# A change to a kernel

A Trainium2 kernel in raw Bass. Each change is traced through the code before it is run; then its result is given, and at the end why.

## The inputs

From the reference program:

~~~python
kernel_name = 'mk_decoder_postln_d4_seqx_r4_3a42c5'
~~~

The reference program's inputs, by name, type and shape:

~~~text
x: float32 [2, 1024, 256]
ctx_768: float32 [2, 154, 192]
mask_BxS2_bk0: bool [2, 154]
L0_attn_keys: float32 [4, 512, 256]
L0_attn_values: float32 [4, 512, 256]
L0_attn_attn_mask: bool [4, 512]
L0_attn_mu_r: float32 [256]
L0_attn_mu_k: float32 [256]
L0_attn_mu_v: float32 [256]
L0_attn_mu_g: float32 [256]
L0_attn_mu_a: float32 [256]
L0_attn_mu_d: float32 [256]
L0_attn_dA: float32 [256, 64]
L0_attn_dB: float32 [64, 256]
L0_attn_db: float32 [256]
L0_attn_aA: float32 [256, 64]
L0_attn_aB: float32 [64, 256]
L0_attn_ab: float32 [256]
L0_attn_gA: float32 [256, 64]
L0_attn_gB: float32 [64, 256]
L0_attn_rW1: float32 [256, 307]
L0_attn_rb1: float32 [307]
L0_attn_rW2: float32 [307, 256]
L0_attn_rb2: float32 [256]
L0_attn_kW1: float32 [256, 307]
L0_attn_kb1: float32 [307]
L0_attn_kW2: float32 [307, 256]
L0_attn_kb2: float32 [256]
L0_attn_vW1: float32 [256, 307]
L0_attn_vb1: float32 [307]
L0_attn_vW2: float32 [307, 256]
L0_attn_vb2: float32 [256]
L0_attn_oW1: float32 [256, 307]
L0_attn_ob1: float32 [307]
L0_attn_oW2: float32 [307, 256]
L0_attn_ob2: float32 [256]
L0_attn_rem_mult: float32 [256]
L0_attn_iclr_mix: float32 [256]
L0_attn_bonus_mult: float32 [256]
L0_attn_ln_g: float32 [256]
L0_attn_ln_b: float32 [256]
L0_xattn_wq: float32 [256, 256]
L0_xattn_bq: float32 [256]
L0_xattn_wk: float32 [192, 256]
L0_xattn_bk: float32 [256]
L0_xattn_wv: float32 [192, 256]
L0_xattn_bv: float32 [256]
L0_xattn_wo: float32 [256, 256]
L0_xattn_bo: float32 [256]
L0_ffn_rms_weight: float32 [256]
L0_ffn_gate_w: float32 [8, 256]
L0_ffn_w1: float32 [8, 896, 256]
L0_ffn_w2: float32 [8, 256, 896]
L0_ffn_w3: float32 [8, 896, 256]
L1_attn_Wq: float32 [256, 256]
L1_attn_Wkv: float32 [256, 512]
L1_attn_q_g: float32 [16]
L1_attn_q_b: float32 [16]
L1_attn_k_g: float32 [16]
L1_attn_k_b: float32 [16]
L1_attn_Wwin: float32 [256, 32]
L1_attn_bwin: float32 [32]
L1_attn_Wout: float32 [256, 256]
L1_xattn_Wq: float32 [256, 256]
L1_xattn_bq: float32 [256]
L1_xattn_Wk: float32 [192, 256]
L1_xattn_bk: float32 [256]
L1_xattn_Wv: float32 [192, 256]
L1_xattn_bv: float32 [256]
L1_xattn_Wo: float32 [256, 256]
L1_xattn_bo: float32 [256]
L1_ffn_w1: float32 [1024, 256]
L1_ffn_b1: float32 [1024]
L1_ffn_w2: float32 [256, 1024]
L1_ffn_b2: float32 [256]
L2_attn_q_w: float32 [256, 256]
L2_attn_kv_w: float32 [32, 256]
L2_attn_proj_w: float32 [256, 256]
L2_attn_proj_b: float32 [256]
L2_xattn_Wq: float32 [256, 256]
L2_xattn_bq: float32 [256]
L2_xattn_Wk: float32 [192, 256]
L2_xattn_bk: float32 [256]
L2_xattn_Wv: float32 [192, 256]
L2_xattn_bv: float32 [256]
L2_ffn_rW1: float32 [256, 1024]
L2_ffn_rb1: float32 [1024]
L2_ffn_rW2: float32 [1024, 1024]
L2_ffn_rb2: float32 [1024]
L2_ffn_rW3: float32 [1024, 8]
L2_ffn_rb3: float32 [8]
L2_ffn_eW1: float32 [8, 256, 1024]
L2_ffn_eb1: float32 [8, 1024]
L2_ffn_eW2: float32 [8, 1024, 256]
L2_ffn_eb2: float32 [8, 256]
L3_attn_Wq: float32 [256, 256]
L3_attn_Wkv: float32 [128, 256]
L3_attn_Wproj: float32 [256, 256]
L3_xattn_ln_x_g: float32 [192]
L3_xattn_ln_x_b: float32 [192]
L3_xattn_ln_l_g: float32 [256]
L3_xattn_ln_l_b: float32 [256]
L3_xattn_qn_g: float32 [64]
L3_xattn_kn_g: float32 [64]
L3_xattn_Wq: float32 [256, 256]
L3_xattn_Wkv: float32 [512, 192]
L3_xattn_Wlkv: float32 [512, 256]
L3_xattn_Wo: float32 [256, 256]
L3_xattn_bo: float32 [256]
L3_ffn_W1: float32 [1024, 256]
L3_ffn_b1: float32 [1024]
L3_ffn_W2: float32 [256, 1024]
L3_ffn_b2: float32 [256]
~~~

## The kernel

This version passes the check below. Parts that the changes do not touch are left out, as marked.

~~~python
from contextlib import ExitStack, contextmanager
import numpy as np
import concourse.bass as bass
from concourse import mybir
F32 = mybir.dt.float32
BF16 = mybir.dt.bfloat16
I32 = mybir.dt.int32
ALU = mybir.AluOpType
ACT = mybir.ActivationFunctionType
AX = mybir.AxisListType
P = 128
B, T, C = 2, 1024, 256
N = B * T
CH = C // P
TC = 512
NTC = N // TC
TT = N // P
TTB = T // P
H, D = 16, 16
HC = P // D
SK, CK = 154, 192
ts = bass.ts
# ... lines 23 to 56 left out
    def __init__(self, sem, credit=CREDIT):
        self.sem, self.credit = sem, credit
    def start(self, e):
        e.sem_inc(self.sem, self.credit)
    def wait(self, e, n):
        e.wait_ge(self.sem, n + self.credit)
# ... lines 63 to 66 left out
def load_constants(k):
    nc = k.nc
    landed = nc.alloc_semaphore("constants_landed")
# ... lines 70 to 80 left out
def normalise(k, name, units, group, eps=None, square_scale=1.0, floor=None, centre=False, gain=None, bias=None, post=None):
    nc = k.nc
    U = len(units)
# ... lines 84 to 86 left out
    with k.sublayer(name) as (sb, sem):
        mean_ready, centred, squared_a, squared_v, summed, rooted, set_up, step, spread_out, applied = (sem(n) for n in (
            "mean_ready", "centred", "squared_a", "squared_v", "summed", "rooted", "set_up", "step", "spread_out", "applied"))
        parts_max = max(len(parts) for parts in units)
        sq, root, eps_col = sb("sq", [P, U, parts_max, TC]), sb("root", [P, TC]), sb("eps", [P, 1])
        by_act = [centre or u % 2 == 0 for u in range(U)]
        count = lambda u, act: sum(by_act[:u + 1]) if act else u + 1 - sum(by_act[:u + 1])
        with nc.Block() as block:
            @block.tensor
            def _(pe):
# ... lines 97 to 103 left out
                for u, parts in enumerate(units):
                    pe.wait_ge(squared_a if by_act[u] else squared_v, count(u, by_act[u]))
# ... lines 106 to 115 left out
            def _(dve):
# ... lines 117 to 132 left out
                if floor is not None:
                    dve.tensor_scalar(root[:], root[:], floor[1], None, floor[0]).then_inc(set_up, 1)
                    dve.wait_ge(set_up, 1 if eps is None else 2)
# ... lines 136 to 151 left out
            def _(act):
# ... lines 153 to 163 left out
                act.activation(root[:], total, ACT.Sqrt, bias=0.0 if eps is None else eps_col[:, 0:1], scale=square_scale).then_inc(rooted, 1)
# ... lines 165 to 174 left out
def project(k, name, src, weights, ksizes, msizes, finish, engine, tokens=N, per_chunk=1, chunk=TC, loads=()):
    nc = k.nc
    M = len(msizes)
    banks = M * (8 // M) if M <= 4 else M
# ... lines 179 to 183 left out
    banks = unroll * M
    with k.sublayer(name) as (sb, sem):
        product, taken, landed, own = sem("product"), sem("taken"), sem("landed"), sem("own")
        with nc.Block() as block:
# ... lines 188 to 193 left out
            def _(pe):
                if loads:
                    pe.wait_ge(landed, 16 * len(loads))
                with pe.Fori(0, steps // unroll) as i:
                    for u in range(unroll):
                        for m, msz in enumerate(msizes):
                            bank = k.ps[u * M + m]
                            pe.wait_ge(taken, i * banks + (u * M + m + 1))
                            for kc, ksz in enumerate(ksizes):
                                mm = pe.matmul(bank[:msz, :chunk], weights(kc, m), src(kc, ds((i * unroll + u) * chunk, chunk)),
                                               start=kc == 0, stop=kc == len(ksizes) - 1)
                            mm.then_inc(product, 1)
            def epilogue(e):
                if loads:
                    e.wait_ge(landed, 16 * len(loads))
                e.sem_inc(taken, banks)
                with e.Fori(0, steps // unroll) as i:
                    for u in range(unroll):
                        for m, msz in enumerate(msizes):
                            e.wait_ge(product, i * banks + (u * M + m + 1))
                            finish(e, m, k.ps[u * M + m][:msz, :chunk], ds((i * unroll + u) * chunk, chunk)).then_inc(taken, 1)
            {"vector": block.vector, "scalar": block.scalar}[engine](epilogue)
def diagonal(view, first, blocks, width):
    (ps, pn), (hs, _), (cs, _) = view.ap
    return bass.AP(view.tensor, view.offset + first * hs, [[ps, pn], [hs + width * cs, blocks], [cs, width]])
def attention(k, name, queries, kT, nkeys, values, store, heads, dim, bound=None, mask=None, pack=None, stage_values=None,
              act_banks=(), tile0=0, ntiles=TTB):
    nc = k.nc
    hpc = max(1, heads // CH)
    per = 2 ** (512 // nkeys).bit_length() // 2 if heads == H else 1
    wide = -(-nkeys // 512)
    G = heads // per
    full, left = nkeys // P, nkeys % P
    nT = {1: 4, 3: 1}[wide]
    region = [k.psum[:, wide * b:wide * (b + 1), :].rearrange("p b n -> p (b n)") for b in range(2)]
    t_bank = [k.ps[2 * wide + b] for b in range(nT)]
    if wide == 1:
        o_bank, r_bank, i_bank = k.ps[6][:, 0:C], k.ps[7][:, 0:C], k.ps[7][:, C:C + P]
    else:
        o_bank, r_bank, i_bank = k.ps[7][:, 0:C], k.ps[7][:, C:2 * C], k.ps[7][:, C:C + P]
    sets = []
    if heads == H:
        for q in range(0, heads, 4):
            banks = [[(h, j, P) for h in range(q, q + 4)] for j in range(full)]
            if left:
                banks.append([(None, q // 4, P)])
            sets.append((list(range(q, q + 4)), banks))
    else:
        for h in range(heads):
            banks = [[(h, j, P) for j in range(a, min(a + 4, full))] for a in range(0, full, 4)]
            banks.append([(h, full, left)])
            sets.append(([h], banks))
    NS = len(sets)
    first_bank = [sum(len(b) for _, b in sets[:s]) for s in range(NS + 1)]
    TB = first_bank[-1]
    by_act = [n in act_banks for n in range(TB)]
    taken_before = lambda n, act: sum(1 for m in range(n) if by_act[m] == act)
    NV, NA = taken_before(TB, False), taken_before(TB, True)
    pieces_max = max(sum(len(b) for b in banks) for _, banks in sets)
    half = lambda u, g: (u * G + g) % 2
    with k.sublayer(name) as (sb, sem):
        stage = sb("stage", [P, 2, CH, hpc, P])
        headmask = sb("headmask", [P, hpc, P]) if hpc > 1 else None
        clamped = sb("clamped", [P, 2, per, nkeys]) if bound else None
# ... lines 258 to 260 left out
        prob = sb("prob", [P, 2, heads, nkeys])
        rest = sb("rest", [P, 2, NS, 4, 32]) if pack else None
        unit = sb("unit", [P, left]) if pack else None
        probT = sb("probT", [P, 2, pieces_max, P])
        names = ("q_staged", "s_ready", "s_ok", "s_max", "p_ready", "rest_ready", "t_ready", "taken_v", "taken_a", "pv_ready",
                 "inv_ready", "i_ready", "invT_ready", "r_ready", "scale_ready", "stored", "v_staged")
        (q_staged, s_ready, s_ok, s_max, p_ready, rest_ready, t_ready, taken_v, taken_a, pv_ready,
         inv_ready, i_ready, invT_ready, r_ready, scale_ready, stored, v_staged) = (Signal(sem(n)) for n in names)
        landed = sem("landed")
        def wait_taken(e, t, n):
            m = n % TB
            if by_act[m]:
                taken_a.wait(e, t * NA + n // TB * NA + taken_before(m + 1, True))
            else:
                taken_v.wait(e, t * NV + n // TB * NV + taken_before(m + 1, False))
        def take_bank(e, copy, t, s, n, banks, at):
            t_ready.wait(e, t * TB + n + 1)
            pv_ready.wait(e, t * NS + s - 1)
            rows = banks[0][2]
            return copy(probT[:rows, s % 2, at:at + len(banks), :], t_bank[n % nT][:rows, :len(banks) * P].rearrange("p (b q) -> p b q", q=P))
        def pipelined(e, lead, step):
            lead(0, 0)
            with e.Fori(0, ntiles // 2 - 1) as i:
                for u in range(2):
                    step(i * 2 + u, u, False)
            step(ntiles - 2, 0, False)
            step(ntiles - 1, 1, True)
        with nc.Block() as block:
# ... lines 289 to 296 left out
            def _(pool):
# ... lines 298 to 301 left out
                def stage_queries(t, u):
                    s_ready.wait(pool, (t - 1) * G)
                    for c in range(CH):
                        q = queries[:, c, ds((t + tile0) * P, P)]
                        if headmask is not None:
                            pool.tensor_tensor(stage[:, u, c], q.unsqueeze(1).broadcast_to([P, hpc, P]), headmask[:],
                                               ALU.mult).then_inc(q_staged.sem, 1)
                        else:
                            pool.tensor_copy(stage[:, u, c, 0, :], q).then_inc(q_staged.sem, 1)
                def gather_rest(t, u, s):
                    p_ready.wait(pool, t * G + -(-(4 * s + 4) // per))
                    pv_ready.wait(pool, (t - 1) * NS)
                    pool.tensor_tensor(rest[:, u, s, :, 0:left], prob[:, u, 4 * s:4 * s + 4, P:], unit[:].unsqueeze(1).broadcast_to([P, 4, left]), ALU.mult).then_inc(rest_ready.sem, 1)
                if pack:
                    pool.memset(unit[:], 1.0).then_inc(rest_ready.sem, 1)
                    pool.memset(rest[:], 0.0).then_inc(rest_ready.sem, 1)
                    rest_ready.wait(pool, 2)
                def step(t, u, last):
                    if not last:
                        stage_queries(t + 1, 1 - u)
                    if stage_values:
                        pv_ready.wait(pool, (t - 1) * NS)
                        stage_values(pool, t, u).then_inc(v_staged.sem, 1)
                    if pack:
                        for s in range(NS):
                            gather_rest(t, u, s)
                pipelined(pool, stage_queries, step)
            @block.tensor
            def _(pe):
# ... lines 331 to 356 stand in the diff
                            rest_ready.wait(pe, 2 + t * NS + s + 1)
                        for x, (h, j, rows) in enumerate(bank):
# ... lines 359 to 383 stand in the diff
                    pe.transpose(i_bank[:heads, :], inv[:], k.ident[:]).then_inc(i_ready.sem, 1)
                def spread_inv(t):
                    invT_ready.wait(pe, t + 1)
# ... lines 387 to 410 stand in the diff
                taken_a.start(act)
                scale_ready.start(act)
                def exponentials(t, u, g):
                    s_max.wait(act, t * G + g + 1)
                    pv_ready.wait(act, (t - 1) * NS)
                    for h in range(g * per, (g + 1) * per):
                        src = clamped[:, half(u, g), h % per, :] if bound else region[half(u, g)][:, (h % per) * nkeys:(h % per + 1) * nkeys]
                        a = act.activation(prob[:, u, h, :], src, ACT.Exp, bias=negmax[:, u, h:h + 1], accum_out=rowsum[:, u, h:h + 1])
                    a.then_inc(p_ready.sem, 1)
                def step(t, u, last):
                    g = 0
                    for s in range(NS):
                        while not last and g < -(-G * (s + 1) // NS):
                            exponentials(t + 1, 1 - u, g)
                            g += 1
                        at = 0
                        for b, bank in enumerate(sets[s][1]):
                            n = first_bank[s] + b
                            if by_act[n]:
                                take_bank(act, act.copy, t, s, n, bank, at).then_inc(taken_a.sem, 1)
                            at += len(bank)
                        if s == min(1, NS - 1) and wide == 1:
                            take_scale(t)
                    if wide > 1:
                        take_scale(t)
                def take_scale(t):
                    r_ready.wait(act, t + 1)
                    stored.wait(act, t)
                    act.copy(scale[:], r_bank.rearrange("p (c q) -> p c q", c=CH)).then_inc(scale_ready.sem, 1)
                pipelined(act, lambda t, u: [exponentials(t, u, g) for g in range(G)], step)
            @block.vector
            def _(dve):
                for x in (s_ok, s_max, taken_v, inv_ready, invT_ready, stored):
                    x.start(dve)
                def maxima(t, u, g):
                    s_ready.wait(dve, t * G + g + 1)
                    hs = slice(g * per, (g + 1) * per)
                    src = region[half(u, g)][:, :per * nkeys].rearrange("p (h n) -> p h n", h=per)
                    if bound:
                        p_ready.wait(dve, t * G + g - 1)
                        dve.tensor_scalar(clamped[:, half(u, g)], src, bound, -bound, ALU.min, ALU.max).then_inc(s_ok.sem, 1)
                        s_ok.wait(dve, t * G + g + 1)
                        src = clamped[:, half(u, g)]
                    dve.tensor_reduce(negmax[:, u, hs], src, AX.X, ALU.max, negate=True).then_inc(s_max.sem, 1)
                def step(t, u, last):
                    p_ready.wait(dve, t * G + G)
                    i_ready.wait(dve, t)
                    dve.reciprocal(inv[:], rowsum[:, u]).then_inc(inv_ready.sem, 1)
                    g = 0
                    for s in range(NS):
                        while not last and g < -(-G * (s + 1) // NS):
                            maxima(t + 1, 1 - u, g)
                            g += 1
                        if s == 0 and wide == 1:
                            take_inv(t)
                        at = 0
                        for b, bank in enumerate(sets[s][1]):
                            n = first_bank[s] + b
                            if not by_act[n]:
                                take_bank(dve, dve.tensor_copy, t, s, n, bank, at).then_inc(taken_v.sem, 1)
                            at += len(bank)
                    if wide > 1:
                        take_inv(t)
                    pv_ready.wait(dve, (t + 1) * NS)
                    scale_ready.wait(dve, t + 1)
                    store(dve, ds((t + tile0) * P, P), o_bank.rearrange("p (c q) -> p c q", c=CH), scale[:]).then_inc(stored.sem, 1)
                def take_inv(t):
                    i_ready.wait(dve, t + 1)
                    r_ready.wait(dve, t)
                    dve.tensor_copy(invT[:], i_bank[:heads, :]).then_inc(invT_ready.sem, 1)
                pipelined(dve, lambda t, u: [maxima(t, u, g) for g in range(G)], step)
def context_kv(k, name, Wk, Wv, bk, bv, kT, v, rest=None):
    nc = k.nc
    rows = [P, CK - P]
    kch = [(0, P), (P, SK - P)]
    with k.sublayer(name) as (sb, sem):
        ctx = sb("ctx", [P, 2, B * SK])
        wk, wv = sb("wk", [P, 2, C]), sb("wv", [P, 2, C])
        bk_col, bv_row = sb("bk", [P, CH]), sb("bv", [1, C])
        again = sb("again", [P, 2, B, 4, 32])
        landed, product, again_ready = sem("landed"), sem("product"), sem("again_ready")
        with nc.Block() as block:
            @block.sync
            def _(sp):
                for dst, src in ((ctx, k.inp["ctx"]), (wk, Wk), (wv, Wv)):
                    sp.dma_start(dst[:, 0, :], src[0:P, :]).then_inc(landed, 16)
                    sp.dma_start(dst[:CK - P, 1, :], src[P:CK, :]).then_inc(landed, 16)
# ... lines 498 to 500 left out
            def _(pe):
                pe.wait_ge(landed, 16 * 8)
                for m in range(CH):
                    for c in range(2):
                        mm = pe.matmul(k.ps[m][:, :B * SK], wk[:rows[c], c, ts(m, P)], ctx[:rows[c], c, :], start=c == 0, stop=c == 1)
                    mm.then_inc(product, 1)
                for b in range(B):
                    for j, (k0, kn) in enumerate(kch):
# ... lines 509 to 511 left out
                        pe.matmul(o, k.ones_row[:, :kn], bv_row[:], start=False, stop=True).then_inc(product, 1)
                if rest is not None:
                    pe.wait_ge(again_ready, 5)
                    for b in range(B):
# ... lines 516 to 518 left out
                        pe.matmul(o, k.ones_row[:, :P], bv_row[:], start=False, stop=True).then_inc(product, 1)
            @block.vector
            def _(dve):
                dve.memset(again[:], 0.0).then_inc(again_ready, 1)
                dve.wait_ge(landed, 16 * 8)
                if rest is not None:
                    dve.wait_ge(again_ready, 1)
                    for c in range(2):
                        for b in range(B):
                            tail = ctx[:rows[c], c, b * SK + P:(b + 1) * SK]
                            dve.tensor_copy(again[:rows[c], c, b, :, 0:SK - P], tail.unsqueeze(1).broadcast_to([rows[c], 4, SK - P])).then_inc(again_ready, 1)
                for m in range(CH):
                    dve.wait_ge(product, m + 1)
                    dve.tensor_scalar(kT[:, m, :], k.ps[m][:, :B * SK], bk_col[:, m:m + 1], None, ALU.add)
                for b in range(B):
                    for j, (k0, kn) in enumerate(kch):
                        dve.wait_ge(product, CH + 2 * b + j + 1)
                        dve.tensor_copy(v[:kn, j, b, :], k.ps[2 + 2 * b + j][:kn, :C])
                if rest is not None:
                    for b in range(B):
                        dve.wait_ge(product, CH + 2 * B + b + 1)
# ... lines 540 to 555 left out
def cross_attention_16(k, name, w, clamp=None):
    nc = k.nc
    with ExitStack() as st:
        def sb(n, shape):
            return st.enter_context(nc.sbuf_tensor(f"{name}_{n}", shape, F32))
        kT, v, rest = sb("kT", [P, CH, B * SK]), sb("v", [P, 2, B, C]), sb("rest", [P, B, C])
# ... lines 562 to 579 left out
def rope(k, name, x, cos, sin, rotate):
    nc = k.nc
    units = [(c, t) for c in range(CH) for t in range(NTC)]
    with k.sublayer(name) as (sb, sem):
# ... lines 584 to 586 left out
        with nc.Block() as block:
# ... lines 588 to 592 left out
            def _(dve):
                for u, (c, t) in enumerate(units):
                    at = ts(t % (T // TC), TC)
                    part = x[:, c, ts(t, TC)]
                    dve.wait_ge(turned, u + 1)
                    dve.tensor_tensor(s[:, u, :], k.ps[u], sin[:, at], ALU.mult).then_inc(by_sin, 1)
                    dve.tensor_tensor(part, part, cos[:, at], ALU.mult).then_inc(by_cos, 1)
# ... lines 600 to 602 left out
def token_major(k, name, src, weights, width, store, bias=None, tiles=TT):
    nc = k.nc
    per = max(1, min(512 // width, 4))
    with k.sublayer(name) as (sb, sem):
        product, taken = sem("product"), sem("taken")
        with nc.Block() as block:
            @block.tensor
            def _(pe):
                for t in range(tiles):
# ... lines 612 to 617 left out
                    mm.then_inc(product, 1)
            @block.vector
            def _(dve):
                for t in range(tiles):
                    dve.wait_ge(product, t + 1)
# ... lines 623 to 647 left out
def block_window_attention(k):
    w = lambda n: k.inp[f"L2_attn_{n}"]
    with ExitStack() as st:
# ... lines 651 to 654 left out
        qT, kT, v = sb("qT", [P, CH, N]), sb("kT", [P, N]), sb("v", [P, TT * D])
        wkv, wk8, mask = sb("wkv", [P, CH, 2 * D]), sb("wk8", [P, CH, HC, D]), sb("mask", [P, P])
# ... lines 657 to 666 left out
        def stage_values(pool, t, u):
# ... lines 668 to 670 left out
        attention(k, "L2a_a", qT, lambda c, t: kT[:, ts(t, P)], P, lambda h, j, u: v_head[:, u, h, :],
                  lambda e, tok, sums, scale: e.tensor_tensor(qT[:, :, tok], sums, scale, ALU.mult), H, D,
                  mask=lambda pe, out, t: pe.matmul(out, identb[:], maskb[:].unsqueeze(1).broadcast_to([P, 4, P]), start=True, stop=False, skip_group_check=True),
                  stage_values=stage_values, ntiles=TT)
        square_projection(k, "L2a_o", w("proj_w"), qT, k.zT, w("proj_b"), residual=k.xT)
    layernorm(k, "L2a_ln")
def single_head_cross(k):
    w = lambda n: k.inp[f"L2_xattn_{n}"]
    with ExitStack() as st:
        def sb(n, shape):
            return st.enter_context(k.nc.sbuf_tensor(f"L2x_{n}", shape, F32))
        qT, kT, v = sb("qT", [P, CH, N]), sb("kT", [P, CH, B * SK]), sb("v", [P, 2, B, C])
# ... lines 683 to 690 left out
WIN = 2 * P
KV, REP = 4, 4
def sliding_attention(k):
    w = lambda n: k.inp[f"L3_attn_{n}"]
    with ExitStack() as st:
# ... lines 696 to 700 left out
        identb = st.enter_context(k.nc.sbuf_tensor("L3a_identb", [P, P], BF16))
        maskb = st.enter_context(k.nc.sbuf_tensor("L3a_maskb", [P, TTB * WIN], BF16))
        wkv = sb("wkv", [P, CH, 2 * KV * D])
        with ExitStack() as inner:
            def tmp(n, shape):
                return inner.enter_context(k.nc.sbuf_tensor(f"L3a_{n}", shape, F32))
            mask = tmp("mask", [P, TTB, WIN])
            kT, wk4 = tmp("kT", [P, CH, N]), tmp("wk4", [P, CH, KV, REP, D])
# ... lines 709 to 732 left out
        for b in range(B):
            def stage_values(pool, t, u):
# ... lines 735 to 741 left out
            attention(k, f"L3a_a{b}", qT, lambda c, t: kpad[:, c, b, ds(t * P, WIN)], WIN, lambda h, j, u: v_head[:, u, j, h, :],
                      lambda e, tok, sums, scale: e.tensor_tensor(qT[:, :, tok], sums, scale, ALU.mult), H, D,
                      mask=lambda pe, out, t: pe.matmul(out, identb[:], maskb[:, ds(t * WIN, WIN)].unsqueeze(1).broadcast_to([P, 2, WIN]), start=True,
                                                        stop=False, skip_group_check=True),
                      stage_values=stage_values, act_banks=(1, 4), tile0=b * TTB)
        square_projection(k, "L3a_o", w("Wproj"), qT, k.zT, residual=k.xT)
    layernorm(k, "L3a_ln")
def more_constants():
    p, t = np.arange(P), np.arange(T)
    f = np.float32
    block = np.where((p[:, None] // 64) == (p[None, :] // 64), 0.0, -1e30).astype(f)
    key = np.arange(WIN)[None, :] - P
    seen = (key <= p[:, None]) & (key > p[:, None] - P)
    window = np.stack([np.where(seen & (key + j * P >= 0), 0.0, -1e30) for j in range(TTB)], 1).reshape(P, -1).astype(f)
    theta = (f(1.0) / f(10000.0) ** (np.arange(0, D, 2, dtype=f) / f(D))).astype(f)
    freqs = np.outer(t.astype(f), theta).astype(f)
    cos, sin = np.cos(freqs).T[p % (D // 2)], np.sin(freqs).T[p % (D // 2)]
    rotate = np.zeros((P, P), f)
    for m in range(P):
        rotate[m + D // 2 if m % D < D // 2 else m - D // 2, m] = -1.0 if m % D < D // 2 else 1.0
    f32 = lambda v: np.asarray(v, f)
    moe = {
        "c_iota8": f32(np.broadcast_to(np.arange(8), (P, 8))), "c_iota160": f32(np.broadcast_to(np.arange(160), (P, 160))),
        "c_slot_col": f32(np.stack([p, p + P], 1)), "c_before": f32(p[:, None] < p[None, :]), "c_ones": np.ones((P, P), f),
    }
    moe |= {"c_rel": f32(np.broadcast_to(np.abs(np.arange(17) - 8), (P, 17))), "c_pick": f32(p[:, None] // D == np.arange(HC)[None, :]),
            "c_half_mask": np.repeat(f32(p[:, None] // 64 == np.arange(2)[None, :]), P, axis=1),
            "c_value_mask": f32(np.broadcast_to((p[None, :] // D == np.arange(HC)[:, None]).reshape(1, -1), (P, HC * P))),
            "c_half_value_mask": f32(np.broadcast_to((p[None, :] // 64 == np.arange(2)[:, None]).reshape(1, -1), (P, 2 * P))),
            "c_rest_mask": f32((4 * np.arange(4)[None, :, None] + p[:, None, None] // 32) % HC == (p // D)[None, None, :]).reshape(P, -1),
            "c_spread16": f32(np.arange(C)[None, :] // D == np.arange(H)[:, None]),
            "c_spread4": f32(np.arange(C)[None, :] // 64 == np.arange(4)[:, None]),
            "c_spread1": np.ones((1, C), f),
            "c_spread": f32(p[:, None, None, None] == np.arange(8)[None, None, :, None] * H + np.arange(CH)[None, :, None, None] * HC
# ... lines 776 to 782 stand in the diff
    MH = len(hidden)
    nb = {0: 4, 3: 3, 1: 2}[MH % 4]
    with k.sublayer(name) as (sb, sem):
        h = sb("h", [P, 2, MH, TC])
        pre_ready, h_ready, out_ready, out_taken = (Signal(sem(n)) for n in ("pre_ready", "h_ready", "out_ready", "out_taken"))
        with nc.Block() as block:
            @block.tensor
            def _(pe):
                pre_ready.start(pe)
                out_ready.start(pe)
                with pe.Fori(0, NTC // 2) as i:
                    for u in range(2):
                        tok = ds((i * 2 + u) * TC, TC)
                        for m, msz in enumerate(hidden):
                            n = u * MH + m
                            h_ready.wait(pe, i * 2 * MH + n + 1 - nb)
                            for c in range(CH):
                                mm = pe.matmul(k.ps[n % nb][:msz, :], w1(c, m), src(c, tok), start=c == 0, stop=c == CH - 1)
                            mm.then_inc(pre_ready.sem, 1)
                        h_ready.wait(pe, i * 2 * MH + (u + 1) * MH)
                        for o in range(CH):
                            out_taken.wait(pe, i * 4 + 2 * u + o + 1 - 4)
                            for m, msz in enumerate(hidden):
# ... lines 806 to 829 left out
        summed, spread, step = sem("summed"), sem("spread"), sem("step")
# ... lines 831 to 846 left out
        step = sem("step")
# ... lines 848 to 874 left out
def bitlinear_ffn(k):
    nc = k.nc
    w = lambda n: k.inp[f"L1_ffn_{n}"]
    with ExitStack() as st:
# ... lines 879 to 892 left out
        with k.sublayer("L1f") as (sb, sem):
            stage = sb("stage", [P, CH, P])
# ... lines 895 to 901 left out
            staged, x_turned, eps_set, sq_ready, sd_ready, vstep, q_ready, q_turned, qT_ready, product, pre_ready, gelu_ready, y_ready, y_turned, y_taken = (
# ... lines 903 to 906 left out
            with nc.Block() as block:
                @block.gpsimd
                def _(pool):
                    staged.start(pool)
                    with pool.Fori(0, TT) as i:
                        x_turned.wait(pool, i)
                        pool.tensor_copy(stage[:], k.xT[:, :, ts(i, P)]).then_inc(staged.sem, 1)
                @block.tensor
                def _(pe):
                    for s in (x_turned, q_turned, product, y_turned):
                        s.start(pe)
                    with pe.Fori(0, TT) as i:
# ... lines 919 to 930 left out
                        mm.then_inc(product.sem, 1)
# ... lines 932 to 938 left out
                        mm.then_inc(product.sem, 1)
# ... lines 940 to 961 left out
                def _(dve):
# ... lines 963 to 979 left out
                    with dve.Fori(0, TT) as i:
# ... lines 981 to 983 left out
                        product.wait(dve, 2 * i + 1)
# ... lines 985 to 989 left out
                        product.wait(dve, 2 * i + 2)
# ... lines 991 to 994 left out
def context_layernorm(k, ctx, gain, bias):
    nc = k.nc
    rows, n = [P, CK - P], B * SK
    with k.sublayer("L3x_ctxln") as (sb, sem):
        mean = sb("mean", [P, P])
        sq, rs, eps_col = sb("sq", [P, 2, n]), sb("rs", [P, n]), sb("eps", [P, 1])
        landed, ready, step, squared, rooted = sem("landed"), sem("ready"), sem("step"), sem("squared"), sem("rooted")
        with nc.Block() as block:
            @block.sync
            def _(sp):
                sp.dma_start(mean[:], k.inp["c_mean192"]).then_inc(landed, 16)
# ... lines 1006 to 1016 left out
            def _(dve):
                dve.memset(eps_col[:], 1e-5).then_inc(step, 1)
                dve.wait_ge(ready, 1)
                for c in range(2):
                    dve.tensor_tensor(ctx[:rows[c], c, :], ctx[:rows[c], c, :], k.ps[0][:rows[c], :n], ALU.subtract).then_inc(step, 1)
# ... lines 1022 to 1024 left out
                for c in range(2):
                    dve.tensor_tensor(ctx[:rows[c], c, :], ctx[:rows[c], c, :], rs[:rows[c], :], ALU.mult).then_inc(step, 1)
# ... lines 1027 to 1030 left out
            def _(act):
                act.wait_ge(step, 3)
                for c in range(2):
                    act.activation(sq[:rows[c], c, :], ctx[:rows[c], c, :], ACT.Square).then_inc(squared, 1)
                act.wait_ge(ready, 2)
                act.activation(rs[:], k.ps[1][:, :n], ACT.Sqrt, bias=eps_col[:, 0:1]).then_inc(rooted, 1)
def perceiver_attention(k):
# ... lines 1038 to 1040 left out
    NK = T + SK
    rows = [P, CK - P]
    kch = [(0, P), (P, SK - P)]
    with ExitStack() as st:
        def sb(n, shape, dt=F32):
            return st.enter_context(k.nc.sbuf_tensor(f"L3x_{n}", shape, dt))
        qT, kT, v = sb("qT", [P, CH, N]), sb("kT", [P, CH, B, NK]), sb("v", [P, B, TTB + 2, C])
        maskb, ones_b = sb("maskb", [1, B, SK], BF16), sb("ones_b", [1, P], BF16)
        with ExitStack() as inner:
# ... lines 1050 to 1076 left out
            with k.sublayer("L3x_ckv") as (_, sem):
                product = sem("product")
                with nc.Block() as block:
                    @block.tensor
                    def _(pe):
                        for m in range(CH):
                            for c in range(2):
                                mm = pe.matmul(k.ps[m][:, :B * SK], wkv[:rows[c], c, ts(m, P)], ctx[:rows[c], c, :], start=c == 0, stop=c == 1)
                            mm.then_inc(product, 1)
                        for b in range(B):
                            for j, (k0, kn) in enumerate(kch):
# ... lines 1088 to 1090 left out
                                mm.then_inc(product, 1)
                    @block.vector
                    def _(dve):
                        for m in range(CH):
                            dve.wait_ge(product, m + 1)
                            dve.tensor_copy(kT[:, m, :, T:], k.ps[m][:, :B * SK].rearrange("p (b n) -> p b n", b=B))
                        for b in range(B):
                            for j, (k0, kn) in enumerate(kch):
                                dve.wait_ge(product, CH + 2 * b + j + 1)
# ... lines 1100 to 1107 left out
        for b in range(B):
# ... lines 1109 to 1112 left out
            attention(k, f"L3x_a{b}", qT, lambda c, t: kT[:, c, b, :], NK, lambda h, j, u: v_head[:(P if j <= TTB else SK - P), j, h, :],
                      lambda e, tok, sums, scale: e.tensor_tensor(qT[:, :, tok], sums, scale, ALU.mult), NH, DH,
                      mask=lambda pe, out, t: pe.matmul(out[:, T:], ones_b[:], maskb[:, b, :], start=True, stop=False, skip_group_check=True),
# ... lines 1116 to 1118 left out
NE = 8
def top_two(k, name, logits, first, second, scores):
    nc = k.nc
    with k.sublayer(name) as (sb, sem):
# ... lines 1123 to 1126 left out
        step, landed, exp_ready = sem("step"), sem("landed"), sem("exp_ready")
        spread = lambda v: v.unsqueeze(2).broadcast_to([P, TT, NE])
        with nc.Block() as block:
# ... lines 1130 to 1133 left out
            def _(act):
                act.wait_ge(step, 2)
                act.activation(scores[:], scores[:], ACT.Exp).then_inc(exp_ready, 1)
# ... lines 1137 to 1159 left out
def expert_rows(k, name, by_token, rows_dram):
    nc = k.nc
    with k.sublayer(name) as (sb, sem):
        rows = sb("rows", [NE, N])
        turned, copied, stored = sem("turned"), sem("copied"), sem("stored")
        with nc.Block() as block:
# ... lines 1166 to 1172 left out
            def _(dve):
                for q in range(TT // 4):
                    dve.wait_ge(turned, q + 1)
                    dve.tensor_copy(rows[:, ts(q, 4 * P)], k.ps[q][:NE, :]).then_inc(copied, 1)
# ... lines 1177 to 1183 left out
def moe_top2(k):
# ... lines 1185 to 1187 left out
    with ExitStack() as st:
# ... lines 1189 to 1191 left out
        with ExitStack() as inner:
# ... lines 1193 to 1195 left out
            logits, scores, share = tmp("logits", [P, TT, NE]), tmp("scores", [P, TT, NE]), tmp("share", [P, TT, NE])
# ... lines 1197 to 1203 left out
                step = sem("step")
# ... lines 1205 to 1299 left out
def router(k, logits):
    nc = k.nc
    w = lambda n: k.inp[f"L2_ffn_{n}"]
    with k.sublayer("L2r") as (sb, sem):
# ... lines 1304 to 1307 left out
        product, relu_ready, gate_ready, gate_taken = (Signal(sem(n)) for n in ("product", "relu_ready", "gate_ready", "gate_taken"))
# ... lines 1309 to 1354 left out
def capacity_moe(k):
# ... lines 1356 to 1359 left out
    with ExitStack() as st:
# ... lines 1361 to 1364 left out
        with ExitStack() as inner:
            def tmp(n, shape):
                return inner.enter_context(k.nc.sbuf_tensor(f"L2f_{n}", shape, F32))
            logits, scores, second = tmp("logits", [P, TT, NE]), tmp("scores", [P, TT, NE]), tmp("second", [P, TT, NE])
# ... lines 1369 to 1373 left out
                step, counted, turned, taken = sem("step"), sem("counted"), sem("turned"), sem("taken")
# ... lines 1375 to 1524 left out
        step = sem("step")
# ... lines 1526 to 1536 left out
TAPS = 17
# ... lines 1538 to 1541 left out
def local_attention(k):
    nc = k.nc
    w = lambda n: k.inp[f"L1_attn_{n}"]
    with ExitStack() as st:
# ... lines 1546 to 1550 left out
        with ExitStack() as inner:
# ... lines 1552 to 1585 left out
            flat = penalty[:].rearrange("p t n -> p (t n)")
# ... lines 1587 to 1597 left out
        for b in range(B):
            with k.sublayer(f"L1a{b}") as (sb, sem):
# ... lines 1600 to 1605 left out
                staged, qk_ready, s_ready, vstep, sub_ready, exp_ready, attn_ready, spread_ready, pv_ready, out_ready = (
# ... lines 1607 to 1612 left out
                with nc.Block() as block:
# ... lines 1614 to 1631 left out
                    def _(pe):
# ... lines 1633 to 1636 left out
                        with pe.Fori(0, TTB) as i:
# ... lines 1638 to 1643 left out
                            flat = s[:].rearrange("p w h -> p (w h)")
                            for j in range(-(-TAPS // 8)):
                                rows = min(P, TAPS * H - j * P)
# ... lines 1647 to 1650 left out
                            for c in range(CH):
                                for quad in QUADS:
                                    pv_ready.wait(pe, i * SB + n + 1 - 4)
                                    for t in quad:
                                        rows = min(P, TAPS * H - t // 8 * P)
# ... lines 1656 to 1714 left out
        product = sem("product")
# ... lines 1716 to 1788 left out
        t_s = sb("ts", [P, KD])
        pick = sb("pick", [P, BH])
        out = sb("out", [BH, 2, D, SC])
        step = sem("step")
# ... lines 1793 to 1796 left out
        stored = Signal(sem("stored"), credit=32)
# ... lines 1798 to 1916 left out
    rows = {n: nc.dram_tensor(f"L0a_rows_{n}", (B * C, T), F32, kind="Internal").ap() for n in (*names, "out")}
# ... lines 1918 to 1981 left out
        stored = nc.alloc_semaphore("stored")
# ... lines 1983 to 2056 left out
~~~

## The check

Each version is built for the chip and then run in the instruction-level simulator with its race detector on. The run must end, and the outputs must be finite and agree with the reference within bounds. A version can fail by a data race, a semaphore race, a deadlock, NaN or inf, wrong values, a read of memory that it has not written, or a refusal by the build. The simulator fills memory that was never written with NaN and refuses most reads of bytes that still belong to an earlier tile. The race detector takes semaphore waits and drains, with what follows from them, as order. Queue order serves between TensorE's matmuls and transposes, except in the row-tile case below; on another engine it does not order a compute instruction's write after an earlier compute instruction's read, whatever the distance. It also counts as data races, when nothing orders them, two engines on one PSUM bank and 32-partition quadrant, reads included; two matmuls from different row tiles of one tiling mode into one bank and quadrant; and two Pool instructions in which different Q7 cores both read or both write the same 16 partitions, the cores being counted from each operand's start partition. A wait on an engine's compute instruction covers its earlier compute instructions. Most reads of SBUF or PSUM bytes last written under another tensor's name are refused, padding included.

## Change 1, to the kernel above

~~~diff
--- before.py
+++ after.py
@@ -331,26 +331,30 @@
                 for x in (s_ready, t_ready, pv_ready, i_ready, r_ready):
                     x.start(pe)
                 pe.wait_ge(landed, LOADS)
-                def score_group(t, u, g):
-                    q_staged.wait(pe, (t + 1) * CH)
-                    p_ready.wait(pe, t * G + g - 1)
-                    if mask:
-                        mask(pe, region[half(u, g)][:, :per * nkeys], t)
-                    for h in range(g * per, (g + 1) * per):
-                        ops = [(stage[:, u, h // hpc, h % hpc, :], kT(h // hpc, t))] if hpc > 1 else \
-                              [(stage[:, u, c, 0, :], kT(c, t)) for c in range(CH)]
-                        for b in range(wide):
+                def score_banks(t, u, g):
+                    def make(b):
+                        if b == 0:
+                            q_staged.wait(pe, (t + 1) * CH)
+                            p_ready.wait(pe, t * G + g - 1)
+                            if mask:
+                                mask(pe, region[half(u, g)][:, :per * nkeys], t)
+                        for h in range(g * per, (g + 1) * per):
+                            ops = [(stage[:, u, h // hpc, h % hpc, :], kT(h // hpc, t))] if hpc > 1 else \
+                                  [(stage[:, u, c, 0, :], kT(c, t)) for c in range(CH)]
                             lo, hi = b * 512, min(nkeys, (b + 1) * 512)
                             o = region[half(u, g)][:, (h % per) * nkeys + lo:(h % per) * nkeys + hi]
+                            masked = mask and (wide == 1 or b == wide - 1)
                             for n, (lhsT, rhs) in enumerate(ops):
-                                masked = mask and (wide == 1 or b == wide - 1)
                                 mm = pe.matmul(o, lhsT, rhs if wide == 1 else rhs[:, lo:hi], start=n == 0 and not masked, stop=n == len(ops) - 1,
                                                skip_group_check=bool(masked))
-                    mm.then_inc(s_ready.sem, 1)
-                def turn(t, u, s):
+                        if b == wide - 1:
+                            mm.then_inc(s_ready.sem, 1)
+                    return [lambda b=b: make(b) for b in range(wide)]
+                def turn_banks(t, u, s):
                     hs, banks = sets[s]
-                    p_ready.wait(pe, t * G + hs[-1] // per + 1)
-                    for b, bank in enumerate(banks):
+                    def make(b, bank):
+                        if b == 0:
+                            p_ready.wait(pe, t * G + hs[-1] // per + 1)
                         n = first_bank[s] + b
                         wait_taken(pe, t, n - nT)
                         if bank[0][0] is None:
@@ -359,25 +363,36 @@
                             src = rest[:, u, s].rearrange("p h n -> p (h n)") if h is None else prob[:, u, h, j * P:j * P + rows]
                             mm = pe.transpose(t_bank[n % nT][:rows, ts(x, P)], src, k.ident[:])
                         mm.then_inc(t_ready.sem, 1)
-                def multiply(t, u, s):
+                    return [lambda b=b, bank=bank: make(b, bank) for b, bank in enumerate(banks)]
+                def multiply_banks(t, u, s):
                     hs, banks = sets[s]
                     last = first_bank[s + 1] - 1
-                    for n in range(first_bank[s], last + 1):
-                        if n == last or by_act[n] != by_act[last]:
-                            wait_taken(pe, t, n)
-                    if s == 0:
-                        stored.wait(pe, t)
-                        if stage_values:
-                            v_staged.wait(pe, t + 1)
                     flat = [p for bank in banks for p in bank]
-                    for c in range(CH) if hpc == 1 else [hs[0] // hpc]:
+                    chunks = range(CH) if hpc == 1 else [hs[0] // hpc]
+                    def product(c, slot):
+                        h, j, rows = flat[slot]
                         opening = s == 0 or (hpc > 1 and sets[s - 1][0][0] // hpc != c)
                         closing = s == NS - 1 or (hpc > 1 and sets[s + 1][0][0] // hpc != c)
-                        for slot, (h, j, rows) in enumerate(flat):
-                            lhsT = pack(j) if h is None else values(h, j, u) if hpc > 1 else values(c, j, u)
-                            mm = pe.matmul(o_bank[:, ts(c, P)], lhsT, probT[:rows, s % 2, slot, :],
-                                           start=opening and slot == 0, stop=closing and slot == len(flat) - 1)
-                    mm.then_inc(pv_ready.sem, 1)
+                        lhsT = pack(j) if h is None else values(h, j, u) if hpc > 1 else values(c, j, u)
+                        return pe.matmul(o_bank[:, ts(c, P)], lhsT, probT[:rows, s % 2, slot, :],
+                                         start=opening and slot == 0, stop=closing and slot == len(flat) - 1)
+                    def make(slots):
+                        if slots[0] == 0:
+                            for n in range(first_bank[s], last + 1):
+                                if n == last or by_act[n] != by_act[last]:
+                                    wait_taken(pe, t, n)
+                            if s == 0:
+                                stored.wait(pe, t)
+                                if stage_values:
+                                    v_staged.wait(pe, t + 1)
+                        for c in chunks:
+                            for slot in slots:
+                                mm = product(c, slot)
+                        if slots[-1] == len(flat) - 1:
+                            mm.then_inc(pv_ready.sem, 1)
+                    if len(chunks) > 1 or wide == 1:
+                        return [lambda: make(range(len(flat)))]
+                    return [lambda a=a: make(range(a, min(a + 4, len(flat)))) for a in range(0, len(flat), 4)]
                 def turn_inv(t):
                     inv_ready.wait(pe, t + 1)
                     scale_ready.wait(pe, t * 1)
@@ -387,24 +402,36 @@
                     for c in range(CH):
                         mm = pe.matmul(r_bank[:, ts(c, P)], spread[:, c, :], invT[:], start=True, stop=True)
                     mm.then_inc(r_ready.sem, 1)
+                def run(calls):
+                    for call in calls:
+                        call()
                 def step(t, u, last):
                     g = 0
                     for s in range(NS):
+                        scores = []
                         while not last and g < -(-G * (s + 1) // NS):
-                            score_group(t + 1, 1 - u, g)
+                            scores += score_banks(t + 1, 1 - u, g)
                             g += 1
-                        if s == 0 and wide == 1:
-                            turn_inv(t)
-                        if s == min(1, NS - 1) and wide == 1:
-                            spread_inv(t)
-                        turn(t, u, s)
-                        if s:
-                            multiply(t, u, s - 1)
-                    multiply(t, u, NS - 1)
+                        if wide == 1:
+                            run(scores)
+                            if s == 0:
+                                turn_inv(t)
+                            if s == min(1, NS - 1):
+                                spread_inv(t)
+                            run(turn_banks(t, u, s))
+                            if s:
+                                run(multiply_banks(t, u, s - 1))
+                        else:
+                            others = scores + (multiply_banks(t, u, s - 1) if s else [])
+                            turns = turn_banks(t, u, s)
+                            for n, call in enumerate(turns):
+                                call()
+                                run(others[n * len(others) // len(turns):(n + 1) * len(others) // len(turns)])
+                    run(multiply_banks(t, u, NS - 1))
                     if wide > 1:
                         turn_inv(t)
                         spread_inv(t)
-                pipelined(pe, lambda t, u: [score_group(t, u, g) for g in range(G)], step)
+                pipelined(pe, lambda t, u: [run(score_banks(t, u, g)) for g in range(G)], step)
             @block.scalar
             def _(act):
                 p_ready.start(act)
@@ -776,7 +803,7 @@
                             + (p // D)[None, None, None, :]).reshape(P, -1),
             "c_bh": f32(p[:, None] % 32 == np.arange(32)[None, :])}
     return moe | {"c_block_mask": block, "c_window_mask": window, "c_cos": cos.astype(f), "c_sin": sin.astype(f), "c_rotate": rotate,
-            "c_mean192": np.full((P, P), 1.0 / CK, f), "c_half_ones": ((p[:, None] // 64) == (p[None, :] // 64)).astype(f)}
+            "c_mean192": np.full((P, P), 1.0 / CK, f)}
 ROUND = 12582912.0
 def mlp(k, name, src, w1, hidden, b1, act_fn, w2, finish, extra=0):
     nc = k.nc
~~~

### Trace

1. Hunks in order.
   - `score_group` becomes `score_banks`, a list of `wide` callables. It touches the `region` banks, `q_staged`, `p_ready` and `s_ready`; the increment sits on `b == wide - 1`.
   - `turn` becomes `turn_banks`, one callable per transposed bank. It touches `t_bank`, `p_ready`, `rest_ready`, `taken_v`/`taken_a` and `t_ready`.
   - `multiply` becomes `multiply_banks`, split into groups of four slots when `wide > 1` and one chunk is used. It touches `o_bank`, `probT`, `taken_*`, `stored`, `v_staged` and `pv_ready`.
   - `step` on TensorE keeps the old order for `wide == 1`. For `wide > 1` it deals the score and multiply callables out between the turns.
   - The `pipelined` lead becomes `run(score_banks(...))`.
   - The constant `c_half_ones` is dropped from `more_constants`.

2. `wide == 1` callers. `score_banks` returns one callable, b=0. Its waits, mask, head loop and increment come in the old sequence, since the `for b in range(wide)` loop had a single trip. `turn_banks` runs its banks in order with the `p_ready` wait first. `multiply_banks` returns a single `make(range(len(flat)))`, with `slots[0] == 0` and `slots[-1] == len(flat) - 1` both true, so the waits come first and the increment last. The order in `step` is scores, `turn_inv`, `spread_inv`, turns, multiply, as before. Python capture: `lambda b=b, bank=bank` binds early, and `make`'s names are its own locals. The instruction stream is the same for these layers.

3. Sizes of the wide caller, `perceiver_attention`. `NK = T + SK` = 1024 + 154 = 1178, so `wide = -(-1178 // 512)` = 3. The line that sets `NH` is left out. If it were 16, `per` would be 2**0 // 2 = 0 and `G = heads // per` would divide by zero in the passing code, so `heads != H` and `per` = 1. Hence G = NH and NS = NH. `full` = 9 and `left` = 26, so each set has banks of 4, 4, 1 and 1 pieces: four turns, ten slots. `nT = {1: 4, 3: 1}[wide]` = 1: one transpose bank, `k.ps[6]`. The regions are banks 0-2 and 3-5, and bank 7 holds `o_bank`.

4. PSUM accumulation under interleaving: can a start on one group clear another? Score pieces write banks 0-5, turns bank 6, multiplies bank 7. The mask writes `out[:, T:]`, columns 1024 to 1177, in the region's third bank at b=0, and piece b=2 follows with `start=False`. Nothing placed between them touches that bank. The slots of a multiply accumulate into bank 7 in the same sequence as before, with only other banks' work between. By the Trainium skill, `first_mm` clears only the bank holding its output, so these groups stay whole. Closed.

5. Distribution in `step`, wide case, not last. For s=0 `others` = 3 score pieces and `turns` = 4. The slices n*3//4 to (n+1)*3//4 are [0:0], [0:1], [1:2], [2:3]. TensorE therefore runs turn 0, turn 1, score b0, turn 2, score b1, turn 3, score b2. For s>0 `others` has 6: [0:1], [1:3], [3:4], [4:6], giving turn 0, b0, turn 1, b1, b2, turn 2, first multiply, turn 3, the other two multiplies. Every piece is run once. The old order ran the whole score group ahead of any turn of the set.

6. Does that move make a cycle with VectorE and ScalarE, whose code is unchanged? Take t=0, s=0.
   - The lead ran `score_banks(0, 0, g)` for all g, so `s_ready` counts G (credit apart). VectorE and ScalarE finish their leads, and `p_ready` reaches G.
   - TensorE turn 0 (n=0): `p_ready.wait(pe, t * G + hs[-1] // per + 1)` needs 1, met. `wait_taken(pe, 0, -1)` gives m=15 for NH=4, with n // TB = -1, so the target is at most 0 and it passes. The transposes issue and `t_ready` becomes 1.
   - TensorE turn 1 (n=1): `wait_taken(pe, t, n - nT)` is `wait_taken(pe, 0, 0)`, whose target is `taken_before(1, ...)` = 1. It waits until bank 0 has been copied out of `k.ps[6]`. No score piece of (1, g=0) has been issued.

7. Who copies bank 0? If it belongs to VectorE: `step(0)` runs the reciprocal, whose waits are `p_ready` = G and `i_ready` = 0, both met. Then comes
   `while not last and g < -(-G * (s + 1) // NS): maxima(t + 1, 1 - u, g)`, and only after it the loop with `take_bank(dve, ...)`. The bound at s=0 is 1, so `maxima(1, 1, 0)` runs first, and its first line is `s_ready.wait(dve, t * G + g + 1)`, needing G + 1. That increment is on `if b == wide - 1: mm.then_inc(s_ready.sem, 1)`, piece b=2, which TensorE issues only after turn 3. TensorE is held at turn 1. The queues are in order and nothing else increments `s_ready` or `taken_v`. The cycle closes.

8. Could ScalarE own bank 0 and break it? The `act_banks` argument of this call stands on a left-out line, so both cases matter. ScalarE's `step` also runs `exponentials(t + 1, 1 - u, g)` before its `take_bank`. That begins with `s_max.wait(act, t * G + g + 1)`, needing G + 1 for tile 1, and `s_max` is incremented by VectorE's `maxima(1, 1, 0)`, itself stuck on `s_ready`. The cycle therefore holds whichever engine owns the bank. With `nT` = 4 turns 0 to 3 could have gone ahead, but the wide case has one bank.

9. Does the credit of `Signal` relax it? `start` adds `credit` and `wait` asks for `n + credit`, so a target of 1 still needs one real increment. The old code had no such cycle: the full score group preceded turn 0, so `s_ready` reached G + 1 before TensorE waited on `taken`.

10. Remaining places. `multiply_banks` waits on `taken` of set s-1 at its first slot group. `pv_ready` is incremented on the last slot group, so the `probT` half for set s-2 is free as before. The removed `c_half_ones` is named on no other printed line; where constants are consumed is partly left out, so nothing is concluded from it.

11. Weighing: the wait cycle of steps 6 to 8 is certain on every schedule, at the first wide step of `perceiver_attention`, with TensorE at turn 1, VectorE in `maxima` and ScalarE in `exponentials` or behind it. The interleaving shows no race ahead of it, and the narrow layers keep their order. The forecast is a deadlock.

Verdict before the run: it deadlocks (chance of passing: 3 in 100).

### Result

The version deadlocked.

~~~text
DeadlockException: Deadlock detected!
simulate(): machine quiescent with 14 timeline(s) still parked — deadlock:
  Core 0: PE waits for DVE, DVE waits for PE.
  The program has branches, so an instruction said to be still to come may never run.
  Core 0: PE is stuck at I-23891 (Matmult, kernel.py:364): L3x_a0_taken_v (Sem108) is 8 and must be >= 9. DVE I-24752 (TensorCopy, kernel.py:280) would add 1, but comes 3 instructions after I-24743, where DVE is stuck; 47 more instructions would add to it.
  Core 0: DVE is stuck at I-24743 (TensorReduce, kernel.py:481): L3x_a0_s_ready (Sem102) is 12 and must be >= 13. PE I-23918 (Matmult, kernel.py:348) would add 1, but comes 12 instructions after I-23891, where PE is stuck; 11 more instructions would add to it.
  Core 0: SP is stuck at I-25057 (EventSemaphore, just after kernel.py:294): barrier_Pool_Activation_PE_DVE_SP_release (Sem97) is 0 and must be >= 1. PL I-25060 (EventSema
~~~

## Trying a fix

Steps 6 and 7 found this cycle: PE's `taken_v`, 8 against 9, is turn 1's wait; DVE's `s_ready`, 12 against 13, is `maxima`'s. The message is cut after the SP line. The dealing must place every score piece before turn 1; reordering there spares VectorE and ScalarE.

~~~diff
--- before.py
+++ after.py
@@ -423,8 +423,10 @@
                                 run(multiply_banks(t, u, s - 1))
                         else:
-                            others = scores + (multiply_banks(t, u, s - 1) if s else [])
+                            others = multiply_banks(t, u, s - 1) if s else []
                             turns = turn_banks(t, u, s)
                             for n, call in enumerate(turns):
                                 call()
+                                if n == 0:
+                                    run(scores)
                                 run(others[n * len(others) // len(turns):(n + 1) * len(others) // len(turns)])
                     run(multiply_banks(t, u, NS - 1))
~~~

Turn 0 waits only for the previous set's last copy, whose `maxima` already has its scores. All three score pieces then precede turn 1, so `s_ready` reaches 13 and VectorE proceeds to its copies. Multiplies remain dealt between turns; copies of set s need only multiplies through s - 2. Counts and storage do not change. A later fault hidden by the deadlock, or a left-out line, is the remaining risk; a pass is likely. Chance of passing: 93 in 100.

The patched version passed the check.

The run confirms that this cycle is gone and the check passes; the patched version was not run on a chip. The patch cures the fault, giving up the dealing of score pieces among later turns; at s=0 nothing now stands between turns 1 to 3. "must place" holds only while VectorE and ScalarE keep their order. By the code, another cure is to copy, before `maxima` and `exponentials`, every bank that a turn ahead of the last score piece waits for. At s=0 these are banks 0 to 2; copying bank 0 alone would only move the stop to turn 2. "waits only" omits `p_ready.wait`, already met. The message is cut within the SP line, not after it.

## Why change 1 failed

The deciding rule comes from the code and the message: each queue issues in order, so two engines stop for good when each waits for an increment that stands behind the other's wait. Before the change, the full score group ahead of turn 0 protected these lines, although the wide case has a single transpose bank. A chip would hang as well: the Trainium skill's hang page lists unsatisfiable semaphore waits as a cause.

The trace in hindsight. The forecast was right. Steps 6 and 7 decided it. Step 3 left `NH` open, its line being left out, and step 6 took it as 4 ("m=15 for NH=4"); the message's counts agree with G = 4 at a credit of 8, the credit being inferred. Step 8 covered the left-out `act_banks` argument by treating both owners; the message names VectorE's semaphore, so the ScalarE branch did not occur for bank 0. The pass of the patched version, which at s=0 moves only the score pieces on TensorE, bears out that their place after turn 1 closed the cycle.

To carry over. When instructions on one queue are interleaved anew, check for each wait that the engine meant to satisfy it is not itself held, earlier in its own order and directly or through a third engine, on something that the reordered queue issues only after that wait; a single-buffered bank, as with `nT` = 1, leaves no slack.
